# A change to a kernel

A Trainium2 kernel in raw Bass. Each change is traced through the code before it is run; then its result is given, and at the end why.

## The inputs

From the reference program:

~~~python
kernel_name = 'mk_conv_preact_d1_conv_nchw256_r4_c3fd2f'
_drawn_inputs = setup_inputs
def setup_inputs(seed: int=0):
    np.random.seed(seed)
    _w = jnp.asarray
    def _rec_inputs():
        import jax
        import jax.numpy as jnp
        _gk = jax.random.key(seed)
        x = -0.0001732 + 1 * jax.random.normal(jax.random.fold_in(_gk, 1), (8, 64, 48, 48), jnp.float32)
        return x
    x = _rec_inputs()
    def _L0_conv_setup():
        import jax, jax.numpy as jnp
        import numpy as np
        B, IN_C, OUT_C, K, S, H, W = (8, 64, 64, 3, 8, 48, 48)
        key = jax.random.key(seed)
        k1, k2, k3, k4, k5 = jax.random.split(key, 5)
        fan_in = IN_C * K * K
        return {'x': jax.random.normal(k1, (B, IN_C, H, W), jnp.float32), 'coupler_w': jax.random.normal(k2, (S, IN_C, 1, 1), jnp.float32) * 0.05, 'coupler_b': jax.random.normal(k3, (S,), jnp.float32) * 0.05, 'weight': jax.random.normal(k4, (OUT_C, IN_C, S, K, K), jnp.float32) * (1.0 / np.sqrt(fan_in)), 'bias': jax.random.normal(k5, (OUT_C,), jnp.float32) * 0.05}
    _L0_conv_all = _L0_conv_setup()
    _L0_conv_in = {k: v for k, v in _L0_conv_all.items() if k in ('coupler_w', 'coupler_b', 'weight', 'bias')}
    del _L0_conv_all
    return {'x': x, 'L0_conv_coupler_w': _L0_conv_in['coupler_w'], 'L0_conv_coupler_b': _L0_conv_in['coupler_b'], 'L0_conv_weight': _L0_conv_in['weight'], 'L0_conv_bias': _L0_conv_in['bias']}
def setup_inputs(seed=0):
    import zlib
    import numpy as np
    out = dict(_drawn_inputs(seed))
    spreads = {}
    factors = {'L0_conv_coupler_b': 3.982}
    for name, (base, spread) in spreads.items():
        noise = np.random.default_rng([zlib.crc32(name.encode()), seed]).standard_normal(out[name].shape)
        drawn = base * np.exp(spread * noise) if base else spread * noise
        out[name] = jnp.asarray(drawn.astype(out[name].dtype))
    for name, factor in factors.items():
        out[name] = (out[name] * factor).astype(out[name].dtype)
    return out
~~~

## The kernel

This version passes the check below. Parts that the changes do not touch are left out, as marked.

~~~python
from contextlib import ExitStack
from concourse import mybir
F32 = mybir.dt.float32
F16 = mybir.dt.float16
I32 = mybir.dt.int32
ALU = mybir.AluOpType
ACT = mybir.ActivationFunctionType
AX = mybir.AxisListType
P = 128
IMAGES, C, H, W = 8, 64, 48, 48
SETS, K = 8, 3
HW = H * W
ROUNDS = IMAGES // 2
PW = W // 2
PAIRS = H * PW
TPI = PAIRS // P
TILES = 2 * TPI
PADDED = (H + 2) * PW
N = SETS * C
POINTS = (1, 2, 0, 3)
NP = len(POINTS)
CHUNK = 384
CHUNKS = HW // CHUNK
LOADS = 3
EPS = 1e-5
# ... lines 26 to 32 stand in the diff
PIX = 2 * TILES
SOON = 6
SOON_PIX = 2 * SOON
LOOK = 2
SETS_OF_BANKS = 3
WARM_SMALL = 18
WARM_MORE = 3
W_STEPS = 8
# ... lines 41 to 46 stand in the diff
BIAS_FIRST_AT = (0, 0, 4, 5, 10, 13)
TAIL_PARTS = 2
# ... lines 49 to 62 stand in the diff
        def sem(name):
# ... lines 64 to 75 stand in the diff
        inverse = sb("inverse", [P, 2])
        scale = sb("scale", [P, 2])
        half_scale = sb("half_scale", [P, 2])
        minus_half_scale = sb("minus_half_scale", [P, 2])
        undo = sb("undo", [P, 2])
# ... lines 81 to 91 stand in the diff
        mean_var = sb("mean_var", [P, 2])
        x_sum = sb("x_sum", [P, 2])
# ... lines 94 to 110 left out
        v_head = sb("v_head", [P, NP, PADDED], F16)
        v_tail = sb("v_tail", [P, NP, PADDED], F16)
# ... lines 113 to 116 left out
        share = sb("share", [P, PIX])
# ... lines 118 to 126 stand in the diff
        quarter = sb("quarter", [P, 2, SETS // 4, C])
        mixed = sb("mixed", [P, 2, C])
        x_res = [sb(f"x_res{b}", [P, TPI, 2, C]) for b in range(2)]
# ... lines 130 to 133 left out
        y_out = [sb(f"y_out{b}", [P, TPI, 2, C]) for b in range(2)]
# ... lines 135 to 142 stand in the diff
        consts_loaded = sem("consts_loaded")
        w_loaded = [sem(f"w_loaded{r}") for r in range(K)]
        ready = sem("ready")
# ... lines 146 to 159 stand in the diff
        x_ahead = sem("x_ahead")
# ... lines 161 to 167 left out
        bounds_set = sem("bounds_set")
        scale_ready = sem("scale_ready")
        v_done = sem("v_done")
        v_first = [sem(f"v_first{k}") for k in range(NP)]
        v_scaled = sem("v_scaled")
        edge_done = sem("edge_done")
        h_done = sem("h_done")
        t_done = sem("t_done")
        h_first = sem("h_first")
        h_zero = sem("h_zero")
        t_first = sem("t_first")
# ... lines 179 to 185 stand in the diff
        exp_rest = sem("exp_rest")
# ... lines 187 to 189 left out
        ops_in = [[sem(f"ops_in{b}_{g}") for g in range(2)] for b in range(2)]
        m1_done = sem("m1_done")
        m2_done = sem("m2_done")
        m1_copied = sem("m1_copied")
        seeded = sem("seeded")
        y_done = sem("y_done")
        even_done = sem("even_done")
        negated = sem("negated")
# ... lines 198 to 208 left out
        stored = [sem(f"stored{b}") for b in range(2)]
# ... lines 210 to 217 left out
        def point_operands(k, rows=slice(0, H)):
# ... lines 219 to 224 left out
        def x_part(m, k):
            cols = slice(k * (HW // LOADS), (k + 1) * (HW // LOADS))
            return x_raw[:, cols], x_pair[m, :, cols]
        block = ctx.enter_context(nc.Block())
        @block.sync
        def _(sp):
            def wait(signal, value):
# ... lines 232 to 285 stand in the diff
                sp.dma_start(out_v[ROUNDS - 1, 1, :, TPI - 1, :],
                             y_out[1][:, TPI - 1, :, :].rearrange("p a c -> p (a c)")).then_inc(stored[1], 16)
            def store(b, n, t0, t1):
                wait(out_done, n * TILES + b * TPI + t1 + 1)
                sp.dma_start(out_v[n, b, :, t0:t1, :],
                             y_out[b][:, t0:t1, :, :].rearrange("p t a c -> p t (a c)")).then_inc(stored[b], 16)
            for k in range(LOADS):
                sp.dma_start(*x_part(0, k)).then_inc(x_loaded[k], 16)
# ... lines 294 to 304 stand in the diff
            def round_(n, more):
                wait(half_done, n * TILES + SETS_OF_BANKS)
                wait(out_done, n * TILES + 1)
# ... lines 308 to 328 left out
        def _(pe):
# ... lines 330 to 338 left out
            def logits(m):
                pe.wait_ge(h_done, m * NP + 2)
                pe.wait_ge(t_done, m * NP + 2)
                lg = logit_ps.rearrange("p (b t a s) -> p t a b s", b=2, t=TPI, a=2)
                for t in range(TPI):
                    at = slice(PW + t * P, PW + (t + 1) * P)
                    parts = [(v, k, c) for k in range(2) for v, c in ((v_head, 0), (v_head, 1), (v_tail, 0))]
                    for n, (v, k, c) in enumerate(parts):
# ... lines 347 to 430 stand in the diff
                    if i < TILES - 2 and not (begin and i == 0):
                        first_points(i + 2, n, begin and i + 2 == FIRST_TILES)
                    elif i >= TILES - 2 and more:
                        first_points(i + 2 - TILES, n + 1)
# ... lines 435 to 438 left out
            def warm_small(count):
                for k in range(count):
                    nc.tensor.matmul(w_bank[:, 2 * P:3 * P], ones[:, :], ones[:, :], start=True, stop=True)
            pe.wait_ge(ready, 1)
# ... lines 443 to 471 stand in the diff
            round_(ROUNDS - 1, False)
            pe.wait_ge(xb_done, ROUNDS * 2 * BIAS_PARTS)
            for k in range(0, SETS, 2):
                pe.wait_ge(last_steps[0], k + 2)
                last = nc.tensor.matmul(w_bank[:, 0:2 * C], eye_mat, last_prod[:, k:k + 2, :].rearrange("p s c -> p (s c)"),
# ... lines 477 to 482 left out
        def _(act):
# ... lines 484 to 494 left out
            def scaled_point(m, k):
                act.wait_ge(scale_ready, m + 1)
                act.wait_ge(v_done, (m - 1) * NP + k + 1)
                if k >= 2:
                    act.wait_ge(edge_done, m * 2 + k - 1)
                act.activation(v_pts[:, k, :], v_pts[:, k, :], ACT.Identity, bias=shift[:, 0:1] if k == 0 else 0.0,
                               scale=norm_scale[:, 0:1]).then_inc(v_scaled, 1)
# ... lines 502 to 512 stand in the diff
                act.activation(v_head[:, k, PW:PW + PAIRS], v_pts[:, k, :], ACT.Copy).then_inc(h_done, 1)
            def first_heads(k, part):
# ... lines 515 to 518 left out
                lo, hi = ((0, FIRST_PAIRS), (FIRST_PAIRS, PAIRS))[part]
                if part == 1:
                    act.wait_ge(h_done, k)
# ... lines 522 to 584 left out
            def copy_m1(i, n):
                act.wait_ge(m1_done, n * TILES + i + 1)
                act.wait_ge(seeded, n * 2 * TILES + 2 * i + 2)
                act.activation(m1_sb[:, i % LOOK, :], pair[i % SETS_OF_BANKS][:, 0, :], ACT.Copy) \
                    .then_inc(m1_copied, SEEDED + 1 if isinstance(n, int) and n == 0 and i == SEEDED else 1)
# ... lines 590 to 598 left out
            def round_(n, more, ahead, copied=0):
                for i in range(TILES):
# ... lines 601 to 620 left out
                    if ahead and i == LOAD_AT:
# ... lines 622 to 637 stand in the diff
                act.activation(cw_pts[:, 0, 0, :], cw_pair, ACT.Copy, scale=minus_half_scale[:, 1:2]).then_inc(c_heads, 1)
            def bound_of(r):
# ... lines 640 to 682 stand in the diff
            round_(0, True, True, 3)
# ... lines 684 to 687 left out
        def _(dve):
# ... lines 689 to 766 left out
            def seed(i, n, pixels=(0, 1)):
                plus, minus = (pair[i % SETS_OF_BANKS][:, a, :] for a in range(2))
                m1 = m1_sb[:, i % LOOK, :]
                if 0 in pixels:
                    dve.wait_ge(m2_done, n * TILES + i + 1)
                    dve.wait_ge(m1_copied, n * TILES + i + 1)
                    dve.tensor_tensor(plus, minus, m1, ALU.add).then_inc(seeded, 1)
                if 1 in pixels:
                    dve.tensor_tensor(minus, m1, minus, ALU.subtract).then_inc(seeded, 1)
# ... lines 776 to 827 left out
            def round_(n, more, begin=False):
                for i in range(TILES):
# ... lines 830 to 876 left out
                    if i + 2 < TILES:
                        seed(i + 2, n)
                    elif more:
                        seed(i + 2 - TILES, n + 1)
                if more:
# ... lines 882 to 913 stand in the diff
                dve.scalar_tensor_tensor(cw_pts[:, 1, 1:3, :], cw_two, half_scale[:, 1:2], cw_pts[:, 0, 1:3, :],
                                         ALU.mult, ALU.subtract)
                dve.scalar_tensor_tensor(cw_pts[:, 1, 0, :], cw_pair, minus_half_scale[:, 1:2], cw_pts[:, 0, 0, :],
                                         ALU.mult, ALU.subtract).then_inc(c_tails, 1)
            def first_input_point(part):
                rows = (slice(0, FIRST_ROWS), slice(FIRST_ROWS, H))[part]
# ... lines 920 to 923 left out
            def first_head(k):
                dve.wait_ge(v_first[k], (1, 2)[k])
                dve.tensor_scalar(v_head[:, k, PW:PW + FIRST_PAIRS], v_pts[:, k, 0:FIRST_PAIRS], norm_scale[:, 0:1], None,
                                  ALU.mult).then_inc(h_zero, 1)
            def input_tails_of(k, part, nth=0):
                lo, hi = ((0, FIRST_PAIRS), (FIRST_PAIRS, PAIRS))[part]
                if part == 0:
                    dve.wait_ge(h_zero if k < 2 else h_first, k + 1 if k < 2 else k - 1)
                else:
                    dve.wait_ge(h_done, nth)
                dve.scalar_tensor_tensor(v_tail[:, k, PW + lo:PW + hi], v_pts[:, k, lo:hi], norm_scale[:, 0:1],
                                         v_head[:, k, PW + lo:PW + hi], ALU.mult, ALU.subtract) \
# ... lines 936 to 942 stand in the diff
                                  ALU.bitwise_and).then_inc(w_chain, 1)
                dve.wait_ge(w_chain, 3)
                dve.reciprocal(inverse[:, :], magnitude[:, :]).then_inc(w_chain, 1)
                dve.wait_ge(w_chain, 4)
                for dst, by in ((half_scale, W_TOP / 2), (scale, W_TOP), (minus_half_scale, -W_TOP / 2)):
# ... lines 948 to 954 stand in the diff
            aggregate(0)
            dve.wait_ge(consts_loaded, 16)
            dve.tensor_reduce(w_max[:, 1:2], cw_pair, axis=AX.X, op=ALU.max,
                              apply_absolute_value=True).then_inc(w_chain, 1)
            group_variance(0)
            dve.tensor_scalar(twice_mean[:, :], group_ps[:, 0:1], 2.0, None, ALU.mult).then_inc(prep, 1)
# ... lines 961 to 963 left out
                first_head(k)
# ... lines 965 to 987 stand in the diff
            add_up(0, 0)
# ... lines 989 to 998 left out
        def _(pool):
            def inverse_deviation(m):
                pool.wait_ge(prep, m * PREP_CHAIN + 5)
                pool.tensor_tensor(rstd[:, :], var_eps[:, :], minus_half[:, :], ALU.pow).then_inc(rstd_done, 1)
# ... lines 1003 to 1013 stand in the diff
                for part in range(TAIL_PARTS):
                    lo, hi = part * (PAIRS // TAIL_PARTS), (part + 1) * (PAIRS // TAIL_PARTS)
                    last = pool.tensor_tensor(v_tail[:, k, PW + lo:PW + hi], v_pts[:, k, lo:hi],
                                              v_head[:, k, PW + lo:PW + hi], ALU.subtract)
                last.then_inc(t_done, 1)
            def input_point(m, k):
                pool.wait_ge(x_ahead, m * 16)
                pool.wait_ge(x_moments, m * 4)
                pool.wait_ge(t_done, m * NP - NP + 2 * (k // 2) + 2)
# ... lines 1023 to 1077 left out
            last.then_inc(ready, 1)
            pool.wait_ge(ready, 1)
            pool.memset(quarter[:, 0, 0, 0:1], 0.0).then_inc(half_used, LOOK)
            pool.memset(mixed[:, 0, 0:1], 0.0).then_inc(out_done, 1)
            for b in range(2):
                pool.memset(y_out[b][:, 0, 0, 0:1], 0.0).then_inc(stored[b], 16)
            for j in range(LOADS - 1):
                pool.wait_ge(x_loaded[j], 16)
# ... lines 1086 to 1102 stand in the diff
            for nth, k in enumerate((1, 0)):
                rest_head(k, nth)
            for k in range(2, NP):
                raw_point(k, LOADS - 1)
            def late_tails(k):
                pool.wait_ge(h_done, k + 1)
                pool.wait_ge(t_done, k)
                cols = slice(PW + FIRST_PAIRS, PW + PAIRS)
# ... lines 1111 to 1118 left out
            pool.wait_ge(consts_loaded, 16)
# ... lines 1120 to 1123 left out
def kernel(x, L0_conv_coupler_w, L0_conv_coupler_b, L0_conv_weight, L0_conv_bias):
    import numpy as np
    import concourse.bacc as bacc
    from concourse.bass_utils import run_bass_kernel_spmd
# ... lines 1128 to 1135 stand in the diff
    coupler = np.zeros((P, 2 * SETS), np.float32)
    for b in range(2):
# ... lines 1138 to 1149 stand in the diff
    nc = bacc.Bacc("TRN2", target_bir_lowering=False, num_devices=1)
    args = {name: nc.dram_tensor(name, a.shape, F32, kind="ExternalInput").ap() for name, a in host.items()}
    out = nc.dram_tensor("out", x_pix.shape, F32, kind="ExternalOutput").ap()
    program(nc, out=out, **args)
    got = run_bass_kernel_spmd(nc, [host], core_ids=[0]).results[0]["out"]
    return got.reshape(IMAGES, H, W, C).transpose(0, 3, 1, 2)
~~~

## The check

Each version is built for the chip and then run in the instruction-level simulator with its race detector on. The run must end, and the outputs must be finite and agree with the reference within bounds. A version can fail by a data race, a semaphore race, a deadlock, NaN or inf, wrong values, a read of memory that it has not written, or a refusal by the build. The simulator fills memory that was never written with NaN and refuses most reads of bytes that still belong to an earlier tile. The race detector takes semaphore waits and drains, with what follows from them, as order. Queue order serves between TensorE's matmuls and transposes, except in the row-tile case below; on another engine it does not order a compute instruction's write after an earlier compute instruction's read, whatever the distance. It also counts as data races, when nothing orders them, two engines on one PSUM bank and 32-partition quadrant, reads included; two matmuls from different row tiles of one tiling mode into one bank and quadrant; and two Pool instructions in which different Q7 cores both read or both write the same 16 partitions, the cores being counted from each operand's start partition. A wait on an engine's compute instruction covers its earlier compute instructions. Most reads of SBUF or PSUM bytes last written under another tensor's name are refused, padding included.

## Change 1, to the kernel above

~~~diff
--- before.py
+++ after.py
@@ -26,7 +26,6 @@
 X_SCALE = 512.0
 W_TOP = 2.0 ** 14
 TINY = 2.0 ** -100
-W_TAILS_OF_POINT = ((3, 3), (5, 5), (8, 8), (9, 9))
 FIRST_ROWS = 24
 FIRST_PAIRS = FIRST_ROWS * PW
 FIRST_TILES = 4
@@ -41,6 +40,7 @@
 SCALED_STEPS = 6
 PREP_CHAIN = 15
 F_PARTS = 4
+FIRST_PARTS = 2
 BIAS_TILES = 3
 BIAS_PARTS = TPI // BIAS_TILES
 BIAS_AT = (0, 0, 1, 2, 3, 4)
@@ -49,14 +49,14 @@
 SUMS_AT = (4, 4)
 SQUARES_AT = (5, 6)
 EVEN_TILES = 3
-SEEDED = 2
+SEEDED = 1
 NEG_COLS = (K - 1) * PW + SEEDED * P
 POINTS_AT = (5, 6, 7, 8)
 HEADS_AT = (9, 10, 12, 13)
 TAILS_TILE = (8, 9, 11, 12)
 EDGES_AT = 11
 LOAD_AT = 14
-def program(nc, x, x_pix, weight, weight_mix, constants, out):
+def program(nc, x, x_pix, weight, constants, out):
     with ExitStack() as ctx:
         def sb(name, shape, dt=F32):
             return ctx.enter_context(nc.sbuf_tensor(name, shape, dt))
@@ -64,12 +64,11 @@
             return ctx.enter_context(nc.semaphore(name))
         w_raw = sb("w_raw", [P, K, K, N])
         w_junk = sb("w_junk", [P, K, N])
-        w_mix = sb("w_mix", [P, 2, N])
-        w_mix_head = sb("w_mix_head", [P, 2, N], F16)
-        w_pt2 = sb("w_pt2", [P, K, N])
-        w_head = sb("w_head", [P, NP, K, N], F16)
-        w_tail = sb("w_tail", [P, NP, 2, N], F16)
-        w_max_part = sb("w_max_part", [P, K])
+        w_sum2 = sb("w_sum2", [P, N])
+        w_pt2 = sb("w_pt2", [P, N])
+        w_head = sb("w_head", [P, 2, K, N], F16)
+        w_tail = sb("w_tail", [P, 2, K, N], F16)
+        w_max_part = sb("w_max_part", [P, K + 1])
         w_max = sb("w_max", [P, 2])
         tiny = sb("tiny", [P, 2])
         magnitude = sb("magnitude", [P, 2])
@@ -81,11 +80,13 @@
         ones = sb("ones", [P, P])
         ones_exp = sb("ones_exp", [1, 1])
         cw_pts = sb("cw_pts", [P, 2, 3, 2 * SETS], F16)
-        consts = sb("consts", [P, 3 * P + 2 * SETS + SETS + C])
+        consts = sb("consts", [P, 3 * P + 2 * SETS + SETS + C + 1])
+        sign_mat = sb("sign_mat", [P, P])
         mean_mat, diff_mat, eye_mat = (consts[:, k * P:(k + 1) * P] for k in range(3))
         cw_pair = consts[:, 3 * P:3 * P + 2 * SETS]
         cb_all = consts[:, 3 * P + 2 * SETS:3 * P + 3 * SETS]
         bias_all = consts[:, 3 * P + 3 * SETS:3 * P + 3 * SETS + C]
+        sign = consts[:, 3 * P + 3 * SETS + C:3 * P + 3 * SETS + C + 1]
         minus_half = sb("minus_half", [P, 1])
         x_raw = sb("x_raw", [P, HW])
         stats = sb("stats", [P, CHUNKS, 6])
@@ -118,9 +119,8 @@
         mix = sb("mix", [P, PIX, SETS])
         sel_next = sb("sel_next", [P, PIX * (SETS + 1)])
         sel_now = sb("sel_now", [P, PIX * (SETS + 1)])
-        op = [sb(f"op{b}", [P, 2, NP, PADDED], F16) for b in range(2)]
+        op = [sb(f"op{b}", [P, 2, 2, PADDED], F16) for b in range(2)]
         op_neg = sb("op_neg", [P, 2, NEG_COLS], F16)
-        op_two = [sb(f"op_two{b}", [P, 2, PADDED], F16) for b in range(2)]
         m1_sb = sb("m1_sb", [P, LOOK, N])
         high = sb("high", [P, 2, SETS // 2, C])
         half = sb("half", [P, LOOK, 2, SETS // 2, C])
@@ -135,8 +135,7 @@
         pair = [ctx.enter_context(nc.psum_tensor(f"pair{s}", [P, 2, N], F32)) for s in range(SETS_OF_BANKS)]
         side = ctx.enter_context(nc.psum_tensor("side", [P, N], F32))
         w_bank = ctx.enter_context(nc.psum_tensor("w_bank", [P, N], F32))
-        w_outer = y_out[1][:, :, :, :].rearrange("p t a c -> p (t a c)")[:, 0:N]
-        w_pt1 = [pair[2][:, 0, :], pair[2][:, 1, :], w_bank[:, :]]
+        w_pts = [w_bank[:, :], pair[2][:, 1, :], w_pt2[:, :]]
         logit_ps = side[:, 0:PIX * SETS]
         group_ps = side[:, PIX * SETS:PIX * SETS + 3]
         bound_ps = side[:, PIX * SETS + 4:PIX * SETS + 6]
@@ -146,14 +145,13 @@
         w_bounds = sem("w_bounds")
         w_chain = sem("w_chain")
         w_added = sem("w_added")
-        w_point1 = sem("w_point1")
-        w_point2 = sem("w_point2")
+        w_added_up = sem("w_added_up")
         w_row2 = sem("w_row2")
-        w_heads = [sem(f"w_heads{k}") for k in range(NP)]
-        w_tails = sem("w_tails")
-        w_minus = sem("w_minus")
-        w_mix_loaded = sem("w_mix_loaded")
-        w_mix_heads = sem("w_mix_heads")
+        w_row2_outer = sem("w_row2_outer")
+        w_middle = sem("w_middle")
+        sign_made = sem("sign_made")
+        w_heads = [sem(f"w_heads{k}") for k in range(2)]
+        w_tails = [sem(f"w_tails{k}") for k in range(2)]
         c_heads = sem("c_heads")
         c_tails = sem("c_tails")
         x_loaded = [sem(f"x_loaded{k}") for k in range(LOADS)]
@@ -179,7 +177,6 @@
         late_scaled = sem("late_scaled")
         first_pt = [sem(f"first_pt{k}") for k in range(2)]
         first_late = sem("first_late")
-        rest_in = [sem(f"rest_in{g}") for g in range(2)]
         logit_done = sem("logit_done")
         exp_done = sem("exp_done")
         rest_steps = sem("rest_steps")
@@ -232,54 +229,26 @@
                 sp.wait_ge(signal, value)
                 sp.nop(nofuse=True)
             def fill_ops(b, g, m):
-                lo, pts = C * b, slice(2 * g, 2 * g + 2)
-                heads = v_head[lo:lo + C, pts, :]
-                wait(h_done, m * NP + 2 * g + 2)
-                sp.dma_start(op[b][0:C, :, pts, :], heads.unsqueeze(1).to_broadcast([C, 2, 2, PADDED])) \
-                    .then_inc(ops_in[b][g], 16)
-                sp.dma_start(op[b][C:P, 1, pts, 0:PAIRS], heads[:, :, PW:PW + PAIRS]).then_inc(ops_in[b][g], 16)
-                if g == 0:
-                    sp.dma_start(op_two[b][C:P, :, :], v_head[lo:lo + C, 1, :].unsqueeze(1).to_broadcast([C, 2, PADDED])) \
-                        .then_inc(ops_in[b][g], 16)
-                else:
-                    sp.dma_start(op_two[b][0:C, :, :], heads).then_inc(ops_in[b][g], 16)
-                wait(t_done, m * NP + 2 * g + 2)
-                sp.dma_start(op[b][C:P, 0, pts, :], v_tail[lo:lo + C, pts, :]).then_inc(ops_in[b][g], 16)
-            def first_fill_head(k):
-                cols, below = slice(0, PW + FIRST_PAIRS), slice(0, FIRST_PAIRS)
-                wait(h_zero, k + 1)
-                sp.dma_start(op[0][0:C, 0, k, cols], v_head[0:C, k, cols]).then_inc(first_pt[k], 16)
-                sp.dma_start(op[0][C:P, 1, k, below], v_head[0:C, k, PW:PW + FIRST_PAIRS]).then_inc(first_pt[k], 16)
-            def first_fill_tail(k):
-                cols = slice(0, PW + FIRST_PAIRS)
-                wait(t_first, k + 1)
-                sp.dma_start(op[0][C:P, 0, k, cols], v_tail[0:C, k, cols]).then_inc(first_pt[k], 16)
-            def first_fill_late():
-                pts, cols, below = slice(2, NP), slice(0, PW + FIRST_PAIRS), slice(0, FIRST_PAIRS)
-                heads = v_head[0:C, pts, :]
-                wait(h_first, NP - 2)
-                sp.dma_start(op[0][0:C, 0, pts, cols], heads[:, :, cols]).then_inc(first_late, 16)
-                sp.dma_start(op[0][0:C, 1, pts, cols], heads[:, :, cols]).then_inc(first_late, 16)
-                sp.dma_start(op[0][C:P, 1, pts, below], heads[:, :, PW:PW + FIRST_PAIRS]).then_inc(first_late, 16)
-                sp.dma_start(op_two[0][0:C, :, cols], heads[:, :, cols]).then_inc(first_late, 16)
-                wait(t_first, NP)
-                sp.dma_start(op[0][C:P, 0, pts, cols], v_tail[0:C, pts, cols]).then_inc(first_late, 16)
+                lo = C * b
+                for part, (done, src) in enumerate(((h_done, v_head), (t_done, v_tail))):
+                    wait(done, m * NP + 2 * g + 2)
+                    for half_of_array in range(2):
+                        at = C * half_of_array
+                        sp.dma_start(op[b][at:at + C, part, g, :], src[lo:lo + C, 2 * g + half_of_array, :]) \
+                            .then_inc(ops_in[b][g], 16)
+            def first_fill(k, part):
+                at, cols = C * (k % 2), slice(0, PW + FIRST_PAIRS)
+                src = (v_head, v_tail)[part]
+                sp.dma_start(op[0][at:at + C, part, k // 2, cols], src[0:C, k, cols]) \
+                    .then_inc(first_pt[k] if k < 2 else first_late, 16)
             def rest_fill(g):
-                pts = slice(2 * g, 2 * g + 2)
-                cols, below = slice(PW + FIRST_PAIRS, PADDED), slice(FIRST_PAIRS, PAIRS)
-                heads = v_head[0:C, pts, :]
-                wait(h_done, 2 * g + 2)
-                sp.dma_start(op[0][0:C, 0, pts, cols], heads[:, :, cols]).then_inc(ops_in[0][g], 16)
-                sp.dma_start(op[0][0:C, 1, pts, cols], heads[:, :, cols]).then_inc(rest_in[g], 16)
-                sp.dma_start(op[0][C:P, 1, pts, below], heads[:, :, PW + FIRST_PAIRS:PW + PAIRS]).then_inc(ops_in[0][g], 16)
-                if g == 0:
-                    sp.dma_start(op_two[0][C:P, :, cols],
-                                 v_head[0:C, 1, cols].unsqueeze(1).to_broadcast([C, 2, PADDED - PW - FIRST_PAIRS])) \
-                        .then_inc(ops_in[0][g], 16)
-                else:
-                    sp.dma_start(op_two[0][0:C, :, cols], heads[:, :, cols]).then_inc(ops_in[0][g], 16)
-                wait(t_done, 2 * g + 2)
-                sp.dma_start(op[0][C:P, 0, pts, cols], v_tail[0:C, pts, cols]).then_inc(ops_in[0][g], 16)
+                cols = slice(PW + FIRST_PAIRS, PADDED)
+                for part, (done, src) in enumerate(((h_done, v_head), (t_done, v_tail))):
+                    wait(done, 2 * g + 2)
+                    for half_of_array in range(2):
+                        at = C * half_of_array
+                        sp.dma_start(op[0][at:at + C, part, g, cols], src[0:C, 2 * g + half_of_array, cols]) \
+                            .then_inc(ops_in[0][g], 16)
             def load_res(b, n):
                 sp.dma_start(x_res[b].rearrange("p t a c -> p t (a c)"), x_pix_v[n, b, :, :, :]).then_inc(xres_in[b], 16)
             def last_store():
@@ -294,11 +263,18 @@
             sp.dma_start(consts[:, :], constants).then_inc(consts_loaded, 16)
             for r in range(K):
                 sp.dma_start(w_raw[:, r, :, :].rearrange("p b n -> p (b n)"), weight[:, r, :]).then_inc(w_loaded[r], 16)
-            sp.dma_start(w_mix[:, :, :].rearrange("p b n -> p (b n)"), weight_mix).then_inc(w_mix_loaded, 16)
             for k in range(2):
-                first_fill_head(k)
-                first_fill_tail(k)
-            first_fill_late()
+                wait(h_zero, k + 1)
+                first_fill(k, 0)
+            for k in range(2):
+                wait(t_first, k + 1)
+                first_fill(k, 1)
+            wait(h_first, NP - 2)
+            for k in range(2, NP):
+                first_fill(k, 0)
+            wait(t_first, NP)
+            for k in range(2, NP):
+                first_fill(k, 1)
             rest_fill(0)
             load_res(0, 0)
             rest_fill(1)
@@ -347,84 +323,73 @@
                         last = nc.tensor.matmul(lg[:, t, :, :, :], v[:, k, at], cw_pts[:, c, 1 - k:3 - k, :],
                                                 start=n == 0, stop=n == len(parts) - 1)
                 last.then_inc(logit_done, 1)
-            def point_rows(x, j, at, dst, fresh, rows=range(K)):
+            HALVES = (slice(0, C), slice(C, P))
+            TERMS = ((0, w_head), (1, w_head), (0, w_tail))
+            def shared(b, j, t, dsts, fresh, term, rows=range(K)):
+                part, w = TERMS[term]
                 for r in rows:
-                    nc.tensor.matmul(dst, x[:, 0, at + r * PW:at + r * PW + P], w_head[:, j, r, :],
-                                     start=fresh and r == 0, stop=False, skip_group_check=True)
-            def point_fifth(b, j, at, dst):
-                after = slice(at + 2 * PW, at + 2 * PW + P)
-                nc.tensor.matmul(dst, op[b][:, 0, j, after] if j == 0 else op_two[b][:, j - 2, after], w_tail[:, j, 1, :],
-                                 start=False, stop=False, skip_group_check=True)
-            def point_tails(x, j, at, dst):
-                return nc.tensor.matmul(dst, x[:, 1, at:at + P], w_tail[:, j, 0, :],
-                                        start=False, stop=True, skip_group_check=True)
-            def point(b, j, t, dst, fresh, first=False):
-                at = t * P
-                x = op[b][:, :, j, :]
-                if first:
+                    at = t * P + r * PW
+                    for lanes, dst in zip(HALVES, dsts):
+                        last = nc.tensor.matmul(dst, op[b][lanes, part, j, at:at + P], w[lanes, j, r, :],
+                                                start=fresh and term == 0 and r == 0, stop=term == 2 and r == K - 1,
+                                                skip_group_check=True)
+                        yield last
+            def whole(x, t, dst, fresh, term, rows=range(K)):
+                part, w = TERMS[term]
+                for r in rows:
+                    at = t * P + r * PW
+                    last = nc.tensor.matmul(dst, x[:, part, at:at + P], w[:, 0, r, :],
+                                            start=fresh and term == 0 and r == 0, stop=term == 2 and r == K - 1,
+                                            skip_group_check=True)
+                return last
+            def point_pair(b, j, t, dsts, fresh, begin=False):
+                if begin:
                     pe.wait_ge(w_heads[j], 1)
-                point_rows(x, j, at, dst, fresh)
-                if first:
-                    pe.wait_ge(w_tails, W_TAILS_OF_POINT[j][0])
-                    if j == 3:
-                        pe.wait_ge(w_minus, 1)
-                if j != 1:
-                    point_fifth(b, j, at, dst)
-                if first:
-                    pe.wait_ge(w_tails, W_TAILS_OF_POINT[j][1])
-                return point_tails(x, j, at, dst)
+                for term in range(len(TERMS)):
+                    if begin and term == 2:
+                        pe.wait_ge(w_tails[j], 1)
+                    *_, upper, lower = shared(b, j, t, dsts, fresh, term)
+                return upper, lower
+            def banks(i):
+                return pair[i % SETS_OF_BANKS][:, 0, :], pair[i % SETS_OF_BANKS][:, 1, :]
             def first_sums():
-                dsts = [(i, pair[i][:, a, :]) for i in range(2) for a in range(2 if i < SEEDED else 1)]
                 for r in range(K):
                     pe.wait_ge(w_heads[0], r + 1)
-                    for i, dst in dsts:
-                        point_rows(op[0][:, :, 0, :], 0, i * P, dst, True, (r,))
-                pe.wait_ge(w_tails, K)
-                for i, dst in dsts:
-                    point_fifth(0, 0, i * P, dst)
-                    last = point_tails(op[0][:, :, 0, :], 0, i * P, dst)
-                last.then_inc(m1_done, 2)
-                pe.wait_ge(w_point2, 2)
-                point(0, 0, 2, pair[2][:, 0, :], True).then_inc(m1_done, 1)
-            def second_heads():
-                pe.wait_ge(first_pt[1], 16 * (F_PARTS + 1))
-                pe.wait_ge(w_heads[1], 1)
+                    for term in range(2):
+                        whole(op[0][:, :, 0, :], 0, banks(0)[0], True, term, (r,))
+                    for term in range(2):
+                        *_, last = shared(0, 0, 1, banks(1), True, term, (r,))
+                pe.wait_ge(w_tails[0], 2)
+                for term in range(2):
+                    *_, last = shared(0, 0, 2, banks(2), True, term)
+                pe.wait_ge(w_tails[0], K)
                 for i in range(SEEDED, 3):
-                    point_rows(op[0][:, :, 1, :], 1, i * P, pair[i][:, 1, :], True)
+                    *_, upper, lower = shared(0, 0, i, banks(i), True, 2)
+                    upper.then_inc(m1_done, SEEDED + 1 if i == SEEDED else 1)
+                    lower.then_inc(m2_done, SEEDED + 1 if i == SEEDED else 1)
+                whole(op[0][:, :, 0, :], 0, banks(0)[0], True, 2)
                 pe.wait_ge(negated, 1)
-                for i in range(SEEDED):
-                    point_rows(op[0][:, :, 1, :], 1, i * P, pair[i][:, 0, :], False)
-                    point_rows(op_neg, 1, i * P, pair[i][:, 1, :], False)
-            def second_tails():
-                pe.wait_ge(w_tails, W_TAILS_OF_POINT[1][1])
-                for i in range(SEEDED):
-                    point_tails(op[0][:, :, 1, :], 1, i * P, pair[i][:, 0, :])
-                    point_tails(op_neg, 1, i * P, pair[i][:, 1, :]).then_inc(m2_done, 1)
-                for i in range(SEEDED, 3):
-                    point_tails(op[0][:, :, 1, :], 1, i * P, pair[i][:, 1, :]).then_inc(m2_done, 1)
-            def first_point(i, a, n, first=False):
+                for term in range(len(TERMS)):
+                    whole(op_neg, 0, banks(0)[1], True, term)
+            def first_points(i, n, filled=False):
                 b, t = i // TPI, i % TPI
+                if t == 0 or filled:
+                    pe.wait_ge(ops_in[b][0], (n + 1) * 16 * F_PARTS)
                 pe.wait_ge(half_done, n * TILES + i + 1)
-                point(b, a, t, pair[i % SETS_OF_BANKS][:, a, :], True, first).then_inc((m1_done, m2_done)[a], 1)
-            def first_points(i, n, filled=False):
-                if i % TPI == 0 or filled:
-                    pe.wait_ge(ops_in[i // TPI][0], (n + 1) * 16 * F_PARTS)
-                if filled:
-                    pe.wait_ge(rest_in[0], 16)
-                for a in range(2):
-                    first_point(i, a, n)
+                upper, lower = point_pair(b, 0, t, banks(i), True)
+                upper.then_inc(m1_done, 1)
+                lower.then_inc(m2_done, 1)
             def last_points(i, n, begin=False):
-                b, t, s = i // TPI, i % TPI, i % SETS_OF_BANKS
+                b, t = i // TPI, i % TPI
                 if begin and i == 0:
-                    pe.wait_ge(first_late, 16 * (F_PARTS + 1))
+                    pe.wait_ge(first_late, 16 * F_PARTS)
                 elif t == 0 or (begin and i == FIRST_TILES):
                     pe.wait_ge(ops_in[b][1], (n + 1) * 16 * F_PARTS)
-                if begin and i == FIRST_TILES:
-                    pe.wait_ge(rest_in[1], 16)
-                for a in range(2):
-                    if not begin or i >= SEEDED:
-                        pe.wait_ge(seeded, n * 2 * TILES + 2 * i + a + 1 + 2 * LOOK)
-                    point(b, 2 + a, t, pair[s][:, a, :], False, begin and i == 0).then_inc(y_done, 1)
+                if not begin or i >= SEEDED:
+                    pe.wait_ge(seeded, n * 2 * TILES + 2 * i + 2 + 2 * LOOK)
+                upper, lower = point_pair(b, 1, t, banks(i), False, begin and i == 0)
+                upper.then_inc(y_done, 1)
+                lower.then_inc(y_done, 1)
             def round_(n, more, begin=False):
                 for i in range(TILES):
                     last_points(i, n, begin)
@@ -443,29 +408,25 @@
             warm_small(WARM_SMALL)
             pe.wait_ge(consts_loaded, 16)
             group_sums(0)
-            def kernel_point1(r, columns):
-                for kx in columns:
-                    last = nc.tensor.matmul(w_pt1[r], eye_mat[:, :], w_raw[:, r, kx, :], start=kx == 0, stop=kx == 1)
-                return last
+            def kernel_sum(r):
+                nc.tensor.matmul(w_pts[r], eye_mat, w_raw[:, r, 0, :], start=True, stop=False)
+                nc.tensor.matmul(w_pts[r], eye_mat, w_raw[:, r, 2, :], start=False, stop=False)
+                return nc.tensor.matmul(w_pts[r], sign_mat[:, :], w_raw[:, r, 1, :], start=False, stop=True)
             warm_small(WARM_MORE)
+            pe.wait_ge(sign_made, 1)
             for r in range(2):
                 pe.wait_ge(w_loaded[r], 16)
-                kernel_point1(r, (0, 2, 1)).then_inc(w_point1, 1)
+                kernel_sum(r).then_inc(w_added_up, 1)
             pe.wait_ge(bounds_set, 2)
             pe.wait_ge(w_chain, 2)
             nc.tensor.matmul(bound_ps, ones[:, :], tiny[:, :], start=True, stop=False)
             nc.tensor.matmul(bound_ps, ones[:, :], w_max[:, :], start=False, stop=True).then_inc(w_added, 1)
-            pe.wait_ge(w_loaded[2], 16)
-            nc.tensor.matmul(w_pt1[2], eye_mat[:, :], w_raw[:, 2, 1, :], start=True, stop=False)
-            pe.wait_ge(w_row2, 1)
-            nc.tensor.matmul(w_pt1[2], eye_mat[:, :], w_outer, start=False, stop=True).then_inc(w_point1, 1)
-            pe.wait_ge(first_pt[0], 16 * F_PARTS)
+            for k in range(2):
+                pe.wait_ge(first_pt[k], 16 * FIRST_PARTS)
             first_sums()
-            second_heads()
             pe.wait_ge(c_tails, 1)
-            pe.wait_ge(t_first, 2)
+            pe.wait_ge(t_done, 2)
             logits(0)
-            second_tails()
             round_(0, True, True)
             with pe.Fori(1, ROUNDS - 1) as n:
                 round_(n, True)
@@ -502,11 +463,10 @@
             def input_heads(m, k):
                 act.wait_ge(v_scaled, (m - 1) * NP + k + 1)
                 if k < 2:
-                    act.wait_ge(first_pt[0], 16 * F_PARTS)
-                    act.wait_ge(first_pt[1], 16 * (F_PARTS + 1))
+                    act.wait_ge(first_pt[0], 16 * FIRST_PARTS)
+                    act.wait_ge(first_pt[1], 16 * FIRST_PARTS)
                 else:
-                    act.wait_ge(first_late, 16 * (F_PARTS + 1))
-                act.wait_ge(rest_in[k // 2], 16)
+                    act.wait_ge(first_late, 16 * F_PARTS)
                 for b in range(2):
                     act.wait_ge(ops_in[b][k // 2], m * 16 * F_PARTS)
                 act.wait_ge(logit_done, m)
@@ -622,16 +582,14 @@
                         load_ahead(n + 2)
                     if more and i == 16:
                         exponentials(n + 1)
-            def w_heads_of(k, rows=slice(0, K)):
-                if k == 0 and rows.start < 2:
-                    act.wait_ge(w_point2, rows.stop)
-                elif k == 0:
-                    act.wait_ge(w_point1, K)
-                elif k == 1:
-                    act.wait_ge(w_point2, K)
-                src = (w_pt1[rows.start], w_pt2[:, :, :], w_raw[:, :, 0, :], w_raw[:, :, 2, :])[k]
-                dst = w_head[:, k, rows.start, :] if k == 0 else w_head[:, k, :, :]
-                act.activation(dst, src, ACT.Copy, scale=half_scale[:, 0:1] if k < 2 else scale[:, 0:1]).then_inc(w_heads[k], 1)
+            def w_heads_of(r):
+                if r < 2:
+                    act.wait_ge(w_added_up, r + 1)
+                else:
+                    act.wait_ge(w_row2, 1)
+                act.activation(w_head[:, 0, r, :], w_pts[r], ACT.Copy, scale=half_scale[:, 0:1]).then_inc(w_heads[0], 1)
+            def w_heads_of_outer():
+                act.activation(w_head[:, 1, :, :], w_raw[:, :, 0, :], ACT.Copy, scale=scale[:, 0:1]).then_inc(w_heads[1], 1)
             def coupler_heads():
                 act.activation(cw_pts[:, 0, 1:3, :], cw_pair.unsqueeze(1).to_broadcast([P, 2, 2 * SETS]), ACT.Copy,
                                scale=half_scale[:, 1:2]).then_inc(c_heads, 1)
@@ -640,43 +598,33 @@
                 act.wait_ge(w_loaded[r], 16)
                 if r:
                     act.wait_ge(w_bounds, r)
-                act.activation(w_junk[0:C, :, :], w_raw[0:C, r, :, :], ACT.Abs, accum_out=w_max_part[0:C, r:r + 1]) \
+                lanes, cols = (slice(0, C), slice(0, K)) if r < 2 else (slice(0, P), slice(0, 1))
+                act.activation(w_junk[lanes, cols, :], w_raw[lanes, r, cols, :], ACT.Abs, accum_out=w_max_part[lanes, r:r + 1]) \
                     .then_inc(w_bounds, 1)
             act.wait_ge(ready, 1)
             act.activation(ones_exp[:, :], ones[0:1, 0:1], ACT.Exp)
-            def fill_beside(k):
-                cols = slice(0, PW + FIRST_PAIRS)
-                act.wait_ge(h_zero, k + 1)
-                act.dma_start(op[0][0:C, 1, k, cols], v_head[0:C, k, cols]).then_inc(first_pt[k], 16)
-                if k == 1:
-                    act.dma_start(op_two[0][C:P, :, cols],
-                                  v_head[0:C, 1, cols].unsqueeze(1).to_broadcast([C, 2, PW + FIRST_PAIRS])).then_inc(first_pt[1], 16)
+            act.wait_ge(consts_loaded, 16)
+            act.activation(sign_mat[:, :], eye_mat, ACT.Copy, scale=sign).then_inc(sign_made, 1)
             act.wait_ge(prep, 3)
             for k in range(2, NP):
                 edge(0, k)
             bound_of(0)
             first_heads(2, 0)
-            fill_beside(0)
             bound_of(1)
-            fill_beside(1)
             bound_of(2)
             first_heads(3, 0)
             act.wait_ge(w_chain, SCALED_STEPS)
             for r in range(K):
-                w_heads_of(0, slice(r, r + 1))
+                w_heads_of(r)
             act.wait_ge(w_chain, W_STEPS)
             coupler_heads()
-            w_heads_of(1)
-            act.wait_ge(w_mix_loaded, 16)
-            act.activation(w_mix_head[:, :, :], w_mix[:, :, :], ACT.Copy, scale=scale[:, 0:1]).then_inc(w_mix_heads, 1)
-            act.wait_ge(first_pt[1], 16 * (F_PARTS + 1))
-            act.activation(op_neg[:, :, :], op[0][:, :, 1, 0:NEG_COLS], ACT.Copy, scale=-1.0).then_inc(negated, 1)
-            w_heads_of(2)
-            w_heads_of(3)
-            act.wait_ge(w_tails, 6)
-            act.activation(w_tail[C:P, 3, 1, :], w_tail[C:P, 2, 1, :], ACT.Copy, scale=-1.0).then_inc(w_minus, 1)
+            w_heads_of_outer()
+            for k in range(2):
+                act.wait_ge(first_pt[k], 16 * FIRST_PARTS)
+            act.activation(op_neg[:, :, :], op[0][:, :, 0, 0:NEG_COLS], ACT.Copy, scale=sign).then_inc(negated, 1)
             load_ahead(1)
-            copy_m1(2, 0)
+            for i in range(SEEDED, 3):
+                copy_m1(i, 0)
             first_heads(2, 1)
             exponentials(0, 0)
             first_heads(3, 1)
@@ -882,32 +830,26 @@
                     take_selection(n + 1)
             dve.memset(diff_sq[:, :], 0.0).then_inc(seeded, 2 * (LOOK + SEEDED))
             dve.memset(var_eps[:, :], 0.0).then_inc(half_done, SETS_OF_BANKS)
-            def first_point_tail(r):
-                lo, hi, slot = ((0, C, 0), (C, P, 0), (0, P, 1))[r]
+            def w_tails_of(r):
                 dve.wait_ge(w_heads[0], r + 1)
-                dve.scalar_tensor_tensor(w_tail[lo:hi, 0, slot, :], w_pt1[r][lo:hi, :], half_scale[lo:hi, 0:1],
-                                         w_head[lo:hi, 0, r, :], ALU.mult, ALU.subtract).then_inc(w_tails, 1)
-            def second_point_tails():
+                dve.scalar_tensor_tensor(w_tail[:, 0, r, :], w_pts[r], half_scale[:, 0:1], w_head[:, 0, r, :],
+                                         ALU.mult, ALU.subtract).then_inc(w_tails[0], 1)
+            def w_tails_of_outer():
                 dve.wait_ge(w_heads[1], 1)
-                dve.scalar_tensor_tensor(w_tail[0:C, 1, 0, :], w_pt2[0:C, 0, :], half_scale[0:C, 0:1], w_head[0:C, 1, 0, :],
-                                         ALU.mult, ALU.subtract).then_inc(w_tails, 1)
-                both = w_tail[:, :, :, :].rearrange("p k s n -> p (k s) n")[C:P, 2:6:3, :]
-                dve.scalar_tensor_tensor(both, w_pt2[C:P, 1:3, :], half_scale[C:P, 0:1], w_head[C:P, 1, 1:3, :],
-                                         ALU.mult, ALU.subtract).then_inc(w_tails, 2)
-            def kernel_point2(r):
-                dve.wait_ge(w_point1, r + 1)
-                if r == 2:
-                    dve.wait_ge(w_heads[0], K)
-                dve.scalar_tensor_tensor(w_pt2[:, r, :], w_raw[:, r, 1, :], -2.0, w_pt1[r], ALU.mult, ALU.add) \
-                    .then_inc(w_point2, 1)
-            def mixed_tails():
-                dve.wait_ge(w_mix_heads, 1)
-                dve.scalar_tensor_tensor(w_tail[:, 2:NP, 0, :], w_mix[:, :, :], scale[:, 0:1], w_mix_head[:, :, :],
-                                         ALU.mult, ALU.subtract).then_inc(w_tails, 1)
-            def last_row_tail(k):
-                dve.wait_ge(w_heads[k], 1)
-                dve.scalar_tensor_tensor(w_tail[0:C, k, 1, :], w_raw[0:C, 2, 2 * (k - 2), :], scale[0:C, 0:1],
-                                         w_head[0:C, k, 2, :], ALU.mult, ALU.subtract).then_inc(w_tails, 1)
+                dve.scalar_tensor_tensor(w_tail[:, 1, :, :], w_raw[:, :, 0, :], scale[:, 0:1], w_head[:, 1, :, :],
+                                         ALU.mult, ALU.subtract).then_inc(w_tails[1], 1)
+            def last_kernel_row(step):
+                if step == 0:
+                    dve.wait_ge(w_loaded[2], 16)
+                    dve.tensor_tensor(w_sum2[:, :], w_raw[:, 2, 0, :], w_raw[:, 2, 2, :], ALU.add).then_inc(w_row2_outer, 1)
+                else:
+                    dve.wait_ge(w_row2_outer, 1)
+                    dve.scalar_tensor_tensor(w_pt2[:, :], w_raw[:, 2, 1, :], sign, w_sum2[:, :], ALU.mult, ALU.add) \
+                        .then_inc(w_row2, 1)
+            def middle_bound():
+                dve.wait_ge(w_loaded[2], 16)
+                dve.tensor_reduce(w_max_part[0:C, K:K + 1], w_raw[0:C, 2, 1, :], axis=AX.X, op=ALU.add,
+                                  apply_absolute_value=True).then_inc(w_middle, 1)
             def coupler_tails():
                 cw_two = cw_pair.unsqueeze(1).to_broadcast([P, 2, 2 * SETS])
                 dve.wait_ge(c_heads, 2)
@@ -936,7 +878,8 @@
                     .then_inc((t_first, t_done)[part], 1)
             def weight_bound():
                 dve.wait_ge(w_bounds, K)
-                dve.tensor_reduce(w_max[0:C, 0:1], w_max_part[0:C, :], axis=AX.X, op=ALU.max).then_inc(w_chain, 1)
+                dve.wait_ge(w_middle, 1)
+                dve.tensor_reduce(w_max[:, 0:1], w_max_part[:, :], axis=AX.X, op=ALU.max).then_inc(w_chain, 1)
             def scales():
                 dve.wait_ge(w_added, 1)
                 dve.tensor_scalar(magnitude[:, :].bitcast(I32), bound_ps.bitcast(I32), 0x7F800000, None,
@@ -948,7 +891,7 @@
                     dve.tensor_scalar(dst[:, :], inverse[:, :], by, None, ALU.mult).then_inc(w_chain, 1)
                 dve.tensor_scalar(undo[:, :], magnitude[:, :], 1.0 / (W_TOP * X_SCALE), None, ALU.mult).then_inc(w_chain, 1)
             dve.memset(tiny[:, :], TINY).then_inc(bounds_set, 1)
-            dve.memset(w_max[C:P, 0:1], 0.0).then_inc(bounds_set, 1)
+            dve.memset(w_max_part[C:P, :], 0.0).then_inc(bounds_set, 1)
             for j in range(LOADS):
                 dve.wait_ge(x_loaded[j], 16)
                 statistics(range(j * CHUNKS // LOADS, (j + 1) * CHUNKS // LOADS))
@@ -965,23 +908,20 @@
             for k in range(2):
                 input_tails_of(k, 0)
             first_input_point(1)
-            kernel_point2(0)
+            middle_bound()
             weight_bound()
-            kernel_point2(1)
+            last_kernel_row(0)
             scales()
+            last_kernel_row(1)
             input_tails_of(2, 0)
-            first_point_tail(0)
-            first_point_tail(1)
-            first_point_tail(2)
-            kernel_point2(2)
+            for r in range(K):
+                w_tails_of(r)
             input_tails_of(3, 0)
             coupler_tails()
             input_tails_of(1, 1, 1)
             input_tails_of(0, 1, 2)
-            second_point_tails()
-            mixed_tails()
-            last_row_tail(2)
-            last_row_tail(3)
+            w_tails_of_outer()
+            seed(1, 0)
             with_bias(0, 0)
             maximum(0, 0)
             less_maximum(0, 0)
@@ -1003,11 +943,10 @@
             def input_tails(m, k):
                 pool.wait_ge(h_done, m * NP + k + 1)
                 if k < 2:
-                    pool.wait_ge(first_pt[0], 16 * F_PARTS)
-                    pool.wait_ge(first_pt[1], 16 * (F_PARTS + 1))
+                    pool.wait_ge(first_pt[0], 16 * FIRST_PARTS)
+                    pool.wait_ge(first_pt[1], 16 * FIRST_PARTS)
                 else:
-                    pool.wait_ge(first_late, 16 * (F_PARTS + 1))
-                pool.wait_ge(rest_in[k // 2], 16)
+                    pool.wait_ge(first_late, 16 * F_PARTS)
                 for b in range(2):
                     pool.wait_ge(ops_in[b][k // 2], m * 16 * F_PARTS)
                 pool.wait_ge(logit_done, m)
@@ -1086,17 +1025,12 @@
                 for k in range(1, NP):
                     raw_point(k, j)
             inverse_deviation(0)
-            def outer_columns():
-                pool.wait_ge(stored[1], 16)
-                pool.wait_ge(w_loaded[2], 16)
-                pool.tensor_tensor(w_outer, w_raw[:, 2, 0, :], w_raw[:, 2, 2, :], ALU.add).then_inc(w_row2, 1)
             def rest_head(k, nth):
                 cols = slice(FIRST_PAIRS, PAIRS)
                 pool.wait_ge(v_first[k], (2, LOADS)[k])
                 pool.wait_ge(scale_ready, 1)
                 pool.tensor_tensor(v_head[:, k, PW + FIRST_PAIRS:PW + PAIRS], v_pts[:, k, cols],
                                    norm_scale[:, 0:1].to_broadcast([P, PAIRS - FIRST_PAIRS]), ALU.mult).then_inc(h_done, 1)
-            outer_columns()
             pool.wait_ge(x_loaded[LOADS - 1], 16)
             raw_point(1, LOADS - 1)
             pool.wait_ge(w_chain, W_STEPS)
@@ -1128,8 +1062,7 @@
     x = np.asarray(x)
     x_pix = x.transpose(0, 2, 3, 1).reshape(IMAGES, TPI, P, 2 * C)
     taps = np.asarray(L0_conv_weight).transpose(1, 3, 4, 2, 0).reshape(C, K, K, N)
-    weight = np.tile(taps.reshape(C, K, K * N), (2, 1, 1))
-    weight_mix = np.concatenate([taps[:, 0, 0:K:2, :], taps[:, 1, 0:K:2, :]], axis=0).reshape(P, 2 * N)
+    weight = np.concatenate([taps, taps[:, :, ::-1]], axis=0).reshape(P, K, K * N)
     same_group = np.kron(np.eye(P // 2, dtype=np.float32), np.ones((2, 2), np.float32))
     eye = np.eye(P, dtype=np.float32)
     matrices = np.stack([0.5 * same_group, eye - 0.5 * same_group, eye], axis=1)
@@ -1138,12 +1071,12 @@
         coupler[C * b:C * b + C, SETS * b:SETS * b + SETS] = np.asarray(L0_conv_coupler_w).reshape(SETS, C).T
     constants = np.concatenate([matrices.reshape(P, 3 * P), coupler,
                                 np.broadcast_to(np.asarray(L0_conv_coupler_b), (P, SETS)),
-                                np.broadcast_to(np.asarray(L0_conv_bias), (P, C))], axis=1)
+                                np.broadcast_to(np.asarray(L0_conv_bias), (P, C)),
+                                np.repeat(np.float32([[1.0], [-1.0]]), C, axis=0)], axis=1)
     host = {
         "x": x,
         "x_pix": x_pix,
         "weight": weight,
-        "weight_mix": weight_mix,
         "constants": constants,
     }
     host = {name: np.ascontiguousarray(a) for name, a in host.items()}
~~~

### Trace

1. Hunks in order.
 - Constants: `W_TAILS_OF_POINT` goes, `FIRST_PARTS = 2` comes, `SEEDED` 2→1, and the program loses `weight_mix`.
 - Buffers: `w_head` and `w_tail` become [P,2,K,N], `op` [P,2,2,PADDED], `w_pt2` [P,N], `w_max_part` four columns. New are `w_sum2`, `sign_mat`, `sign`. `op_two` and `w_mix*` go.
 - PSUM: `w_pts` is `w_bank`, `pair[2][:,1]` and the SBUF `w_pt2`.
 - Semaphores: `rest_in`, `w_point*`, `w_minus` go; `w_added_up`, `w_row2_outer`, `w_middle`, `sign_made` come, and `w_tails` is a list.
 - SP fills, PE points (64-row `shared`, 128-row `whole`) and PE start-up are rewritten.
 - ACT and DVE weight preparation is rewritten, with `seed(1, 0)` added. Pool loses `outer_columns`.
 - Host: flipped weights on lanes 64-127, and a sign column.

2. Space and shapes. All large buffers shrink: `op_two` and `w_mix` vanish and `op` halves. `w_sum2` adds 2 KiB and `sign_mat` 512 B. `consts` has 384+16+8+64+1 columns, equal to the host concatenation. This closes.

3. Is the algebra right? Lanes 0-63 hold taps g0,g1,g2; lanes 64-127 hold g2,g1,g0. `kernel_sum` gives g0+g2+sign·g1, so the lower half carries g0−g1+g2, scaled by `half_scale`. Row 2 does the same with `sign` on DVE. `w_raw[:, :, 0, :]` gives g0 above and g2 below, which suits points 2 and 3 of `op[b][:, part, 1]`. For tile 0, `whole` sums both halves into bank 0, and `op_neg`, scaled by `sign`, gives their difference in bank 1, matching `seed`'s ADD and SUBTRACT. `NEG_COLS` = 48+128 = 176 covers r=2 at t=0. Values agree.

4. Could fp16 overflow under the new bound? Row 2 is split: g0 and g2 in column 2 over two lane halves, g1 in column 3. |g0+g1+g2|/2 stays below max(p2,p3)+p2', hence below the bound. The power of two under the bound leaves scaled heads below 2^15. The bound rises from about 3300 to about 4400; tails still give relative errors near 1e-7. No overflow follows.

5. Initialization of `w_max_part`. DVE memsets lanes C:P; ACT `bound_of(2)` later writes [0:P, 2]. ACT waits `prep` 3, raised by DVE after the memset. `middle_bound` writes [0:C,3]; `weight_bound` waits `w_bounds` 3 and `w_middle` 1, and that second wait also covers the memset. Every read byte has a writer.

6. Fill counts. `fill_ops` and `rest_fill` issue 2×2 = 4 DMAs, F_PARTS = 4. `first_fill` gives each of `first_pt[0]` and `first_pt[1]` a head and a tail: 32 = 16·FIRST_PARTS. `first_late` gets four: 64. Every wait is a full total. First fill covers columns 0..599, and tile 3 reads to 384+48+128 = 560. Tile 4 waits `ops_in[0][0]` 64 or `ops_in[0][1]` 64. The removed `rest_in` waits guarded reads now counted in `ops_in`, which `input_heads` and Pool `input_tails` still await.

7. Seeding counters. The memset raises `seeded` by 2·(2+1) = 6. `copy_m1(1,0)` waits `m1_done` 2 and `seeded` 4; `copy_m1(2,0)` waits 3 and 6. `first_sums` raises `m1_done` and `m2_done` by 2 at i=1 and by 1 at i=2, total 3 each. `m1_copied` goes to 2, then 3. `seed(1,0)` waits 2 and 2, and brings `seeded` to 8. `last_points(1)` waits 2+2+4 = 8. Round trip i=0 performs `seed(2, 0)`, giving 10, the value tile 2 wants. `first_points(2)` is skipped at i=0 and `first_points(3)` waits `half_done` 4, one past the initial 3. A middle tile i=9 in round 1 waits 36+18+2+4 = 60; 4+2·28 = 60 after tile 9's seed. The last tile follows the same sum. Counters agree.

8. PSUM weight points. `w_pts[0]` in `w_bank` follows `warm_small` on PE. ACT reads it, then DVE after `w_heads[0]` 1; ACT's next read is `pair[2][:,1]`, another bank. DVE reads that while ACT's r=2 reads SBUF. `first_sums` writes `banks(2)` only after `w_tails[0]` 2, which follows both readers. No bank collision there.

9. Do different row tiles meet in one bank? `shared` zips HALVES with dsts: lanes 0-63 always write `pair[s][:,0]`, lanes 64-127 always `pair[s][:,1]`. Each is 512 fp32, one bank. The two 64-row tiles never share a bank. `whole` is a 128-row mode and writes only `banks(0)` at the start; `last_points(0)` later accumulates there with 64-row tiles. The conflict rule concerns row tiles of one tiling mode, and the 128-row matmul occupies both halves' rows. The Trainium skill's TensorE page says matmuls complete in program order. That accumulation is the riskiest place, yet it holds.

10. Accumulation bits. Each bank's first matmul has start at term 0, r=0; `first_sums` puts term inside r for tiles 0 and 1, still start only once. `seed`'s DVE write leaves bits set, so points 2 and 3 add onto it. Is `y_done` from upper then lower ambiguous? Increments come in issue order from one engine; upper's last matmul precedes its increment and the remaining lower one targets the other bank.

11. Cycles in the start-up. PE `kernel_sum` needs `sign_made`, which ACT raises after `consts_loaded`, before its `prep` wait. DVE `scales` needs `w_added`, after `w_chain` 2. ACT r=2 needs `w_row2`, which DVE issues before `w_tails_of`. DVE `seed(1,0)` needs `copy_m1(1,0)`, needing `first_sums` up to i=1, needing `w_tails[0]` 3, issued earlier on DVE. `negated` precedes `copy_m1` on ACT. `logits(0)` needs `c_tails` and `t_done` 2, both before `seed(1,0)` on DVE; `t_done` 2 covers the earlier `t_first` tails. `w_heads[1]` precedes `op_neg` on ACT, and `w_tails[1]` precedes `seed`. No cycle appears.

12. `logits` writes in the `side` bank holding `bound_ps`; `c_tails` follows `scales` on DVE. `half_scale` in `w_tails_of` is covered by `w_heads[0]`, since ACT waited `w_chain` 6.

13. Operand legality: 64-lane fp16 operands at partition 64, N=512, are legal row tiles. `sign` is a [P,1] fp32 pointer for ACT and DVE, and both waited `consts_loaded`. `w_pts` tails take one PSUM input. Part of SP's reuse waits before `fill_ops` in rounds is left out; the fill granularity by g is unchanged.

14. Forecast: no fault follows from the printed lines. The riskiest access is the 64-row accumulation onto `whole`'s tile-0 banks, closed by in-order matmuls and the upper/lower bank separation in `zip(HALVES, dsts)`. A pass is expected.

Verdict before the run: it passes the check (chance of passing: 77 in 100).

### Result

The version passed the check.

## Why change 1 passed

A near version failed with a data race:

~~~text
PsumBankConflict: PSUM bank conflict (core 0): PE WRITE(pair2) and the earlier Activation READ(pair2) both use PSUM bank 5, partitions 0-31, and nothing orders them: the earlier instruction is Activation instruction #11 and engine PE is only synchronized with Activation instructions through #10.
Prior Instruction I-2658 : ACT Activation wait:S[w_added_up]>=2 out=[dt.float16@w_head_set+512:[[3072, 128], [1, 512]]] in=[dt.float32@pair2_set+512:[[1024, 128], [1, 512]], 0, dt.float32@half_scale_set:[[2, 128], [1, 1]], 0] func=ActivationFunctionType.Copy  update:S[w_heads0]++1
[cut]
~~~

From that version to this one:

~~~diff
--- before.py
+++ after.py
@@ -356,11 +356,11 @@
                 for r in range(K):
                     pe.wait_ge(w_heads[0], r + 1)
-                    if r == K - 1:
-                        pe.wait_ge(w_tails[0], K - 1)
                     for term in range(2):
                         whole(op[0][:, :, 0, :], 0, banks(0)[0], True, term, (r,))
-                    for i in range(SEEDED, 3):
-                        for term in range(2):
-                            *_, last = shared(0, 0, i, banks(i), True, term, (r,))
+                    for term in range(2):
+                        *_, last = shared(0, 0, 1, banks(1), True, term, (r,))
+                pe.wait_ge(w_tails[0], 2)
+                for term in range(2):
+                    *_, last = shared(0, 0, 2, banks(2), True, term)
                 pe.wait_ge(w_tails[0], K)
                 for i in range(SEEDED, 3):
~~~

`w_pts` keeps a weight sum in a bank that a point matmul soon reuses. `w_pts[1]` is `pair[2][:, 1, :]`, which is also the lower destination of `banks(2)`. ACT reads it for the second head in `w_heads_of(1)`, and DVE reads it for the tail in `w_tails_of(1)`.

This version issues no tile 2 matmul inside the `r` loop of `first_sums`. They come after `pe.wait_ge(w_tails[0], 2)`. The second increment comes from DVE's own read of `w_pts[1]`, and that instruction first waits `dve.wait_ge(w_heads[0], r + 1)`, here 2. So both readers have finished before PE writes.

The near version ran `for i in range(SEEDED, 3)` inside the loop and tested the tails only at `r == K - 1`. At `r = 0`, with `w_heads[0]` at 1, `shared(0, 0, 2, ...)` could write `pair[2][:, 1, :]`. The printed ACT instruction reads `pair2_set+512`, waits `w_added_up` at 2 and raises `w_heads0`, so it is the second head. PE was synchronized through ACT #10 only, likely the first head.

The rule comes from the message and from the Trainium skill's PSUM page: a TensorE write and a ScalarE read of one bank and quadrant must be ordered.

The trace in hindsight. The forecast was right. Step 8 decided it: "`first_sums` writes `banks(2)` only after `w_tails[0]` 2, which follows both readers". The near run shows that an order before the first write to `banks(2)` is needed. Step 14 instead named the 64-row accumulation as riskiest; the run of the near version puts the closest break at `pair[2][:, 1, :]`.

Step 2 is false in "All large buffers shrink": `w_raw` stays [P, K, K, N], 18432 bytes per partition. The counts of steps 6 and 7 recompute as written.

Step 5 rested partly on left-out lines, since the printed lines show one `prep` increment and not which instruction raises `prep` to 3; step 13 left the waits before `fill_ops` open. The pass settles both for the simulator, and also the doubts on row tiles and start-up cycles; the chip was not run.

To carry over. When a PSUM bank that holds an intermediate is reused as a matmul destination, find the first write to it in the unrolled loop order and check that a wait before that write, rather than in a later trip, covers every engine that reads the intermediate.
